# A change to a kernel

A Trainium2 kernel in Tile for eight cores. Each change is traced through the code before it is run; then its result is given, and at the end why.

## The inputs

From the reference program:

~~~python
kernel_name = 'mk_sandwich_d1_jaxref_r4_1c79d3'
~~~

The reference program's inputs, by name, type and shape, before any split over the cores:

~~~text
L0_attn_hidden_states: bfloat16 [4, 1024, 256]
L0_attn_Wq: bfloat16 [256, 256]
L0_attn_Wk: bfloat16 [256, 256]
L0_attn_fc1_w: bfloat16 [16, 1]
L0_attn_fc1_b: bfloat16 [16]
L0_attn_fc2_w: bfloat16 [256, 16]
L0_attn_fc2_b: bfloat16 [256]
L0_ffn_gate_w: bfloat16 [256, 8]
L0_ffn_gate_b: bfloat16 [8]
L0_ffn_w1: bfloat16 [8, 256, 1024]
L0_ffn_b1: bfloat16 [8, 1024]
L0_ffn_w2: bfloat16 [8, 1024, 256]
L0_ffn_b2: bfloat16 [8, 256]
~~~

## The kernel

This version passes the check below. Parts that the changes do not touch are left out, as marked.

~~~python
import numpy as np
import ml_dtypes
import concourse.bass as bass
from concourse import mybir
F32 = mybir.dt.float32
F16 = mybir.dt.float16
I32 = mybir.dt.int32
BF = mybir.dt.bfloat16
U32 = mybir.dt.uint32
AF = mybir.ActivationFunctionType
OP = mybir.AluOpType
EPS = 1e-5
# ... lines 13 to 43 left out
    io = np.zeros((128, 16), np.float32)
    io[:, 0:8] = np.arange(8)[None]
    io[:, 8:16] = np.arange(128)[:, None] + 128 * np.arange(8)[None]
    raw = np.concatenate([np.ascontiguousarray(iota).view(np.int16), io.view(np.int16)], axis=1)
    return dyn, mats, np.ascontiguousarray(raw).view(ml_dtypes.bfloat16)
def kernel(tc, ins, outs):
    nc = tc.nc
    x = ins["L0_attn_hidden_states"]
    out = outs[0]
    wq, wk = ins["L0_attn_Wq"], ins["L0_attn_Wk"]
    fc1w, fc1b = ins["L0_attn_fc1_w"], ins["L0_attn_fc1_b"]
    fc2w, fc2b = ins["L0_attn_fc2_w"], ins["L0_attn_fc2_b"]
    gw, gb = ins["L0_ffn_gate_w"], ins["L0_ffn_gate_b"]
    w1, b1, w2, b2 = ins["L0_ffn_w1"], ins["L0_ffn_b1"], ins["L0_ffn_w2"], ins["L0_ffn_b2"]
    ET = mybir.EngineType
    dyn_np, mats_np, raw_np = _consts()
    dyn_d = nc.inline_tensor(dyn_np, name="c_dyn")
    mats_d = nc.inline_tensor(mats_np, name="c_mats")
    raw_d = nc.inline_tensor(raw_np, name="c_raw")
    pid = nc.sync.partition_id()
    c = nc.sync.snap(pid % 2)
    import contextlib
    with contextlib.ExitStack() as es:
        P = es.enter_context(tc.sbuf_pool(name="pers", bufs=1))
        att = contextlib.ExitStack()
        W = att.enter_context(tc.sbuf_pool(name="work", bufs=2))
        def st(shape, dt, name):
            return P.tile(shape, dt, name=name)
        xg4 = [st([128, 2, 2, 256], BF, f"x{h}") for h in range(2)]
        xv = x[0].rearrange("(i two p) d -> two p i d", two=2, p=128)
        for h in range(2):
            for o in range(2):
                src = xv[bass.ds(c, 1)] if o == 0 else xv[bass.ds(1 - c, 1)]
                nc.sync.dma_start(out=xg4[h][:, :, o, :], in_=src[0, :, 2 * h : 2 * h + 2, :])
        def xtile(j):
            return xg4[j // 4][:, (j % 4) // 2, j % 2]
        cst = st([128, 384], BF, "cst")
        nc.scalar.dma_start(out=cst[:], in_=mats_d[:, :])
        ident, UT, ONE = cst[:, 0:128], cst[:, 128:256], cst[:, 256:384]
        wqk = st([128, 2, 2, 256], BF, "wqk")
        nc.scalar.dma_start(out=wqk[:, 0], in_=wk[:, :].rearrange("(h p) d -> p h d", p=128))
        nc.scalar.dma_start(out=wqk[:, 1], in_=wq[:, :].rearrange("(h p) d -> p h d", p=128))
        dyn = st([128, 2304], BF, "dyn")
        nc.sync.dma_start(out=dyn[:], in_=dyn_d[:, :, :][bass.ds(c, 1)][0])
        maskt = dyn[:, 0:256]
        cs = dyn[:, 256:2304].rearrange("p (k j q) -> p k j q", k=2, q=128)
        fw = st([128, 2, 113], BF, "fw")
        nc.gpsimd.memset(fw[:], 0.0)
        fws = st([128, 2, 17], BF, "fws")
        nc.gpsimd.dma_start(out=fws[:, :, 0:16], in_=fc2w[:, :].rearrange("(h p) k -> p h k", p=128))
        nc.gpsimd.dma_start(out=fws[:, :, 16:17], in_=fc2b[:].rearrange("(h p k) -> p h k", p=128, k=1))
        gwt = st([128, 2, 8], BF, "gwt")
        nc.gpsimd.dma_start(out=gwt[:], in_=gw[:, :].rearrange("(h p) e -> p h e", p=128))
        f1 = st([128, 2, 16], BF, "f1")
        nc.gpsimd.dma_start(out=f1[:, 0], in_=fc1w[:, :].rearrange("a b -> b a").partition_broadcast(128))
        nc.gpsimd.dma_start(out=f1[:, 1], in_=fc1b[:].partition_broadcast(128))
        gbt = st([128, 8], BF, "gbt")
        nc.gpsimd.dma_start(out=gbt[:], in_=gb[:].partition_broadcast(128))
        b1r = st([80, 128], BF, "b1r")
        nc.gpsimd.dma_start(out=b1r[0:64], in_=b1[:, :].rearrange("e (f p) -> (e f) p", p=128))
        nc.gpsimd.dma_start(out=b1r[64:80], in_=b2[:, :].rearrange("e (h p) -> (e h) p", p=128))
        w1t = [st([128, 2, 1024], BF, f"w1t{e}") for e in range(8)]
        w2t = [st([128, 8, 256], BF, f"w2t{e}") for e in range(8)]
        raw = st([128, 544], BF, "raw")
        for e in range(8):
            nc.sync.dma_start(out=w1t[e][:], in_=w1[e].rearrange("(h p) f -> p h f", p=128))
            nc.sync.dma_start(out=w2t[e][:], in_=w2[e].rearrange("(f p) d -> p f d", p=128))
            if e == 0:
                nc.sync.dma_start(out=raw[:], in_=raw_d[:, :])
        iota = raw[:, 0:512].bitcast(F16)
        iot = raw[:, 512:544].bitcast(F32)
        io8 = iot[:, 0:8]
        mhalf = st([128, 8], F32, "mhalf")
        nc.gpsimd.memset(mhalf[:], -0.5)
        H = [st([128, 113], BF, f"H{i}") for i in range(4)]
        for i in range(4):
            nc.vector.memset(H[i][:], 0.0)
            nc.vector.memset(H[i][:, 64:65], 1.0)
            nc.vector.memset(H[i][:, 112:113], 1.0)
        Fm = st([113, 264], BF, "Fm")
# ... lines 124 to 137 stand in the diff
        qT = [st([128, 2, 256], BF, f"qT{g}") for g in range(2)]
        xoT = st([128, 2, 512], BF, "xoT")
        rawx = st([128, 4, 8], F32, "rawx")
        nG = st([128, 8], F32, "nG")
        oacc = [st([128, 1], F32, f"oacc{i}") for i in range(4)]
        x1 = [st([128, 256], F32, f"x1{i}") for i in range(4)]
        hib = st([128, 4, 256], BF, "hib")
        c2 = st([128, 4], F32, "c2")
        lg = [st([128, 8], F32, f"lg{i}") for i in range(4)]
        mx = st([128, 4, 8], F32, "mx")
        mi = st([128, 4, 8], U32, "mi")
        b1c = st([128, 80], F32, "b1c")
        b2c = b1c[:, 64:80]
# ... lines 151 to 157 stand in the diff
                    for ih in range(2):
                        nc.tensor.transpose(
                            pt[:, ih, dh * 128 : (dh + 1) * 128],
                            wqk[:, k, dh, ih * 128 : (ih + 1) * 128],
# ... lines 162 to 197 stand in the diff
                        )
                nc.scalar.copy(out=xnT[p // 2][:, :, (p % 2) * 256 : (p % 2 + 1) * 256], in_=pt[:])
            kr, qr = {}, {}
            def kproj(g):
                kr[g] = W.tile([128, 2, 512], BF, name="kr")
                for dh in range(2):
                    pk = PS.tile([128, 512], F32, name="pk", tag="pj")
                    for ih in range(2):
                        nc.tensor.matmul(
                            pk[:], wT[0][:, ih, dh * 128 : (dh + 1) * 128], xnT[g][:, ih],
                            start=(ih == 0), stop=(ih == 1),
                        )
                    nc.scalar.copy(out=kr[g][:, dh], in_=pk[:])
            def qproj(g):
                qr[g] = W.tile([128, 2, 256], BF, name="qr")
                pk = PS.tile([128, 2, 256], F32, name="pk", tag="pj")
                for dh in range(2):
                    for ih in range(2):
                        own = xnT[g][:, ih].rearrange("p (i two q) -> p i two q", two=2, q=128)[:, :, 0, :]
                        nc.tensor.matmul(
                            pk[:, dh], wT[1][:, ih, dh * 128 : (dh + 1) * 128], own,
                            start=(ih == 0), stop=(ih == 1),
                        )
                nc.scalar.copy(out=qr[g][:], in_=pk[:])
            def rope(dst, src, cosap, sinap, shape):
                a = W.tile([128] + shape, BF, name="ra", tag="ra%d" % len(shape))
                b = W.tile([128] + shape, BF, name="rb", tag="rb%d" % len(shape))
                nc.vector.tensor_mul(out=a[:], in0=src, in1=cosap)
                nc.vector.tensor_mul(out=b[:], in0=src, in1=sinap)
                nc.vector.tensor_sub(out=dst[:, 0], in0=a[:, 0], in1=b[:, 1])
                nc.vector.tensor_add(out=dst[:, 1], in0=a[:, 1], in1=b[:, 0])
            def krope(g):
                t = [
                    cs[:, k, 4 * g : 4 * g + 4, :].rearrange("p j q -> p (j q)").unsqueeze(1).to_broadcast([128, 2, 512])
                    for k in range(2)
                ]
                rope(kT[g][:], kr[g][:], t[0], t[1], [2, 512])
            def qrope(g):
                t = [
                    cs[:, k].rearrange("p (i two) q -> p i two q", two=2)[:, 2 * g : 2 * g + 2, 0, :]
                    .unsqueeze(1).to_broadcast([128, 2, 2, 128])
                    for k in range(2)
# ... lines 240 to 254 stand in the diff
            krope(0)
# ... lines 256 to 263 stand in the diff
            nc.tensor.transpose(pf[:, 256:336], b1r[:], cst[0:80, 0:80])
            nc.scalar.copy(out=Fm[0:65, 0:256], in_=pf[0:65, 0:256])
            nc.scalar.copy(out=b1c[:], in_=pf[:, 256:336])
            px = PS.tile([128, 2, 512], BF, name="px", tag="tp")
            for i in range(4):
                for h in range(2):
                    nc.tensor.transpose(
                        px[:, h, i * 128 : (i + 1) * 128], xtile(2 * i)[:, h * 128 : (h + 1) * 128], ident
                    )
            nc.scalar.copy(out=xoT[:], in_=px[:])
            pg0 = PS.tile([128, 64], F32, name="pg0", tag="pj")
            for h in range(2):
                nc.tensor.matmul(pg0[0:113, 0:8], fw[:, h], gwt[:, h], start=(h == 0), stop=(h == 1))
            for h in range(2):
                nc.tensor.matmul(pg0[:, 8:16], ONE, gwt[:, h], start=(h == 0), stop=(h == 1))
            for i in range(4):
                for h in range(2):
                    nc.tensor.matmul(
                        pg0[:, 16 + 8 * i : 24 + 8 * i], xoT[:, h, i * 128 : (i + 1) * 128], gwt[:, h],
                        start=(h == 0), stop=(h == 1),
                    )
            nc.scalar.copy(out=Fm[0:65, 256:264], in_=pg0[0:65, 0:8])
            fhi = st([113, 8], BF, "fhi")
            nc.scalar.copy(out=fhi[96:113], in_=pg0[96:113, 0:8])
            krope(1)
            nc.vector.tensor_sub(out=Fm[96:113, 256:264], in0=pg0[96:113, 0:8], in1=fhi[96:113])
            nc.scalar.activation(out=nG[:], in_=pg0[:, 8:16], func=AF.Copy, scale=-1.0)
            nc.scalar.copy(out=rawx[:].rearrange("p i e -> p (i e)"), in_=pg0[:, 16:48])
            qrope(1)
            def score(i):
                nfull = 256 * i + 256
                ps = PS.tile([128, 1024], F32, name="ps", tag="sc")
                for b0 in range(0, nfull, 512):
                    n = min(512, nfull - b0)
                    last = b0 + n == nfull
                    for dh in range(2):
                        nc.tensor.matmul(
                            ps[:, b0 : b0 + n], qT[i // 2][:, dh, (i % 2) * 128 : (i % 2 + 1) * 128],
                            kT[b0 // 512][:, dh, 0:n], start=(dh == 0), stop=(dh == 1),
                        )
                        if last and dh == 0:
                            nc.tensor.matmul(
                                ps[:, 256 * i : 256 * i + 256], ident, maskt, start=False, stop=False,
                                skip_group_check=True,
                            )
                ex = W.tile([128, 1024], BF, name="ex")
                nc.scalar.activation(
                    out=ex[:, :nfull], in_=ps[:, :nfull], func=AF.Exp, scale=1.0 / 16, accum_out=oacc[i][:]
                )
            py = {}
            def fc(i):
                ht = W.tile([128, 16], F32, name="ht")
                nc.vector.scalar_tensor_tensor(
                    out=ht[:], in0=f1[:, 0], scalar=oacc[i][:, 0:1], in1=f1[:, 1], op0=OP.mult, op1=OP.add
                )
                nc.vector.tensor_scalar_max(out=H[i][:, 0:16], in0=ht[:], scalar1=0.0)
                nc.vector.scalar_tensor_tensor(
                    out=H[i][:, 32:48], in0=ht[:], scalar=0.0, in1=H[i][:, 0:16], op0=OP.max, op1=OP.subtract
                )
                nc.vector.tensor_copy(out=H[i][:, 96:112], in_=H[i][:, 0:16])
                ph = PS.tile([113, 128], BF, name="ph", tag="tp")
# ... lines 325 to 430 stand in the diff
                skip_runtime_bounds_check_because=why,
            )
            return vs
        sh = {}
        for eng, et in ((nc.vector, ET.DVE), (nc.tensor, ET.PE), (nc.scalar, ET.Activation)):
            ns = load8(et, 0, 1, 512, "counts of 512 tokens, clamped to at least 1")
            srs = [eng.shape_register(e) for e in range(8)]
            for g in range(2):
                eng.move_shape(srs[4 * g : 4 * g + 4], [[(1, n)] for n in ns[4 * g : 4 * g + 4]])
            sh[et] = srs
        shV, shP, shA = sh[ET.DVE], sh[ET.PE], sh[ET.Activation]
        PT = st([128, 8, 512], BF, "PT")
        rows = st([128, 2, 512], F16, "rows")
        wrow = st([128, 2, 512], BF, "wrow")
        with tc.psum_pool(name="psB", bufs=2) as PS, tc.manual_schedule(
            engines={ET.PE, ET.Activation, ET.DVE}
        ):
            Pm, xg, hT, py, pg = {}, {}, {}, {}, {}
            def onehot(e):
                Pm[e] = W.tile([128, 4, 512], BF, name="Pm")
                for i in range(4):
                    nc.vector.tensor_scalar(
                        out=Pm[e][:, i].shape_from_register(shV[e]), in0=iota.shape_from_register(shV[e]),
                        scalar1=r1[:, i, e : e + 1], scalar2=None, op0=OP.is_equal,
                    )
            def gather(e, h):
                if h == 0:
                    xg[e] = W.tile([128, 2, 512], BF, name="xg")
                p = PS.tile([128, 512], F32, name="pg", tag="g", bufs=2)
                for i in range(4):
                    nc.tensor.matmul(
                        p[:].shape_from_register(shP[e]), hib[:, i, h * 128 : (h + 1) * 128],
                        Pm[e][:, i].shape_from_register(shP[e]), start=(i == 0), stop=(i == 3),
                    )
                nc.vector.tensor_copy(
                    out=xg[e][:, h].shape_from_register(shV[e]), in_=p[:].shape_from_register(shV[e])
                )
            def ffn1(e, f):
                if f == 0:
                    hT[e] = W.tile([128, 8, 512], BF, name="hT")
                p = PS.tile([128, 512], F32, name="phh", tag="h", bufs=4)
                for h in range(2):
                    nc.tensor.matmul(
                        p[:].shape_from_register(shP[e]), w1t[e][:, h, f * 128 : (f + 1) * 128],
                        xg[e][:, h].shape_from_register(shP[e]), start=(h == 0), stop=(h == 1),
                    )
                nc.scalar.activation(
                    out=hT[e][:, f].shape_from_register(shA[e]), in_=p[:].shape_from_register(shA[e]),
                    func=AF.Gelu, bias=b1c[:, e * 8 + f : e * 8 + f + 1],
                )
            def ffn2(e, f):
                if f == 0:
                    py[e] = [PS.tile([128, 512], F32, name="pyy", tag="y", bufs=2) for _ in range(2)]
                for h in range(2):
                    nc.tensor.matmul(
                        py[e][h][:].shape_from_register(shP[e]), w2t[e][:, f, h * 128 : (h + 1) * 128],
                        hT[e][:, f].shape_from_register(shP[e]), start=(f == 0), stop=(f == 7),
                    )
            def store(e):
                ye = yes[e % 2]
                for h in range(2):
                    nc.vector.tensor_scalar_add(
                        out=ye[:, h].shape_from_register(shV[e]), in0=py[e][h][:].shape_from_register(shV[e]),
                        scalar1=b2c[:, e * 2 + h : e * 2 + h + 1],
                    )
                nc.vector.tensor_copy(out=yT[:, :, bass.ds(bases[e], 512)], in_=ye[:])
            ab = {}
            def scatter_eq(q):
                ab[q] = W.tile([128, 2, 512], BF, name="ab", bufs=8)
                nc.vector.tensor_scalar(
                    out=ab[q][:], in0=rows[:], scalar1=iot[:, 8 + q : 9 + q], scalar2=None, op0=OP.is_equal
                )
                nc.gpsimd.tensor_mul(out=ab[q][:], in0=ab[q][:], in1=wrow[:])
            def scatter_add(q):
                nc.vector.tensor_add(out=PT[:, q], in0=ab[q][:, 0], in1=ab[q][:, 1])
            onehot(0)
            onehot(1)
            for h in range(2):
                gather(0, h)
            sr = st([128, 4, 8], F32, "sr")
            nc.vector.tensor_add(out=sr[:], in0=rk[:], in1=base[:].unsqueeze(1).to_broadcast([128, 4, 8]))
            sk = st([128, 2, 4, 8], F32, "sk")
            nc.vector.tensor_mul(
                out=sk[:], in0=oh[:], in1=sr[:].unsqueeze(1).to_broadcast([128, 2, 4, 8])
            )
            s16 = st([128, 2, 4], F32, "s16")
            nc.vector.tensor_reduce(out=s16[:], in_=sk[:], axis=mybir.AxisListType.X, op=OP.add)
            s16h = st([128, 2, 4], F16, "s16h")
            nc.vector.tensor_copy(out=s16h[:], in_=s16[:])
            wth = st([128, 2, 4], BF, "wth")
            nc.vector.tensor_copy(out=wth[:], in_=wt[:].rearrange("p i k -> p k i"))
            bases = load8(ET.DVE, 1, 0, 1024, "a sum of counts of at most 1024 picks")
            for e in range(9):
                for f in range(8):
                    if e < 8:
                        ffn1(e, f)
                    if e > 0:
                        ffn2(e - 1, f)
                    if e < 7 and f in (1, 3):
                        gather(e + 1, f // 2)
                    if e == 0 and f in (4, 6):
                        for src, dst in ((s16h, rows), (wth, wrow)):
                            k = f // 2 - 2
                            p = PS.tile([128, 512], F32, name="pyy", tag="y", bufs=2)
                            for i in range(4):
                                nc.tensor.matmul(
                                    p[:, i * 128 : (i + 1) * 128], src[:, k, i : i + 1].to_broadcast([128, 128]),
                                    ident, start=True, stop=True,
                                )
                            nc.vector.tensor_copy(out=dst[:, k], in_=p[:])
                    if f == 4 and e + 2 < 8:
                        onehot(e + 2)
                if 0 < e < 5:
                    scatter_eq(2 * e - 2)
                    scatter_eq(2 * e - 1)
                if 4 < e:
                    scatter_add(2 * e - 10)
                    scatter_add(2 * e - 9)
                if e > 0:
                    store(e - 1)
        yq = st([128, 8, 256], BF, "yq")
        fin = st([128, 4, 256], BF, "fin")
        every = st([128, 8, 4, 256], BF, "every")
        with tc.psum_pool(name="psC", bufs=2) as PS, tc.manual_schedule(
            engines={ET.PE, ET.Activation, ET.DVE, ET.Pool}
        ):
            for q in range(8):
                pq = PS.tile([128, 256], BF, name="pq", bufs=4)
                for h in range(2):
                    nc.tensor.transpose(pq[:, h * 128 : (h + 1) * 128], yT[:, h, q * 128 : (q + 1) * 128], ident)
                if q % 2:
# ... lines 562 to 594 stand in the diff
                every[:].rearrange("p r i d -> p r (i d)"), fin[:].rearrange("p i d -> p (i d)"),
                remote_sem=recv, repeat="R p f -> S p R f",
            )
            cc.wait_inc(recv, inc, acquire=[every[:]])
        ov = out[:, :, :].rearrange("b (i two p) d -> b two p i d", two=2, p=128)
        for r in range(8):
            nc.sync.dma_start(out=ov[r // 2, r % 2], in_=every[:, r])
~~~

## The check

Each version is built for the chip and then run in the instruction-level simulator with its race detector on. The run must end, and the outputs must be finite and agree with the reference within bounds. A version can fail by a data race, a semaphore race, a deadlock, NaN or inf, wrong values, a read of memory that it has not written, or a refusal by the build. The simulator fills memory that was never written with NaN and refuses most reads of bytes that still belong to an earlier tile. Tile gives a tile its slot at its first write; tiles of one tag take their slots in the order in which the code first writes them, while other ready work may be reordered; a deadlock over slots is found when the kernel is built.

## Change 1, to the kernel above

~~~diff
--- before.py
+++ after.py
@@ -124,14 +124,21 @@
         nc.vector.memset(Fm[:], 0.0)
         onesf = st([128, 8], F32, "onesf")
         nc.vector.memset(onesf[:], 1.0)
-        dummy = st([128, 1], F32, "dummy")
-        nc.vector.memset(dummy[:], 0.0)
+        epst = st([128, 1], F32, "epst")
+        nc.vector.memset(epst[:], EPS)
         yT = st([128, 2, 1536], BF, "yT")
         yes = [st([128, 2, 512], BF, f"ye{k}") for k in range(2)]
-        def rstd(out_ap, var_ap, n, name):
-            ve = W.tile([128, n], F32, name=name + "ve")
-            nc.gpsimd.tensor_scalar_add(out=ve[:], in0=var_ap, scalar1=EPS)
-            nc.gpsimd.tensor_tensor(out=out_ap, in0=ve[:], in1=mhalf[:, 0:n], op=OP.pow)
+        nc.vector.memset(yes[0][:], 0.0)
+        nc.vector.memset(yes[1][:], 0.0)
+        def rstd(out_ap, var_ap, n, name, pool):
+            t = pool.tile([128, n], F32, name=name + "ln", bufs=4)
+            nc.scalar.activation(out=t[:], in_=var_ap, func=AF.Ln, bias=epst[:, 0:1])
+            nc.scalar.activation(out=out_ap, in_=t[:], func=AF.Exp, scale=-0.5)
+        def junk(n):
+            for _ in range(n):
+                nc.tensor.matmul(
+                    jk[:], ident, wqk[:, 0].rearrange("p h d -> p (h d)"), start=True, stop=True
+                )
         xnT = [st([128, 2, 512], BF, f"xnT{g}") for g in range(2)]
         wT = [st([128, 2, 256], BF, f"wT{k}") for k in range(2)]
         kT = [st([128, 2, 512], BF, f"kT{g}") for g in range(2)]
@@ -151,7 +158,7 @@
         with tc.psum_pool(name="psA", bufs=2) as PS, tc.manual_schedule(
             engines={ET.PE, ET.Activation, ET.DVE, ET.Pool}
         ):
-            nc.scalar.activation(out=dummy[:], in_=dummy[:], func=AF.Exp)
+            nc.scalar.preload_act_table_set("natural_log_exp_and_others")
             for k in range(2):
                 pt = PS.tile([128, 2, 256], BF, name="pt", tag="tp")
                 for dh in range(2):
@@ -162,36 +169,27 @@
                             ident,
                         )
                 nc.scalar.copy(out=wT[k][:], in_=pt[:])
-            nc.gpsimd.memset(yes[0][:], 0.0)
             mvs, rs = {}, {}
             def ln1_stats(p):
                 mv = W.tile([128, 2, 2], F32, name="l1mv", bufs=4)
+                s6 = W.tile([128, 2, 6], F32, name="l1s6", bufs=4)
                 for t in range(2):
-                    s6 = W.tile([128, 6], F32, name="l1s6", bufs=4)
-                    nc.vector.bn_stats(out=s6[:], in_=xtile(2 * p + t))
-                    nc.vector.bn_aggr(out=mv[:, t], in_=s6[:])
+                    nc.vector.bn_stats(out=s6[:, t], in_=xtile(2 * p + t))
+                for t in range(2):
+                    nc.vector.bn_aggr(out=mv[:, t], in_=s6[:, t])
                 r = W.tile([128, 2], F32, name="l1r", bufs=4)
-                rstd(r[:], mv[:, :, 1], 2, "l1")
+                rstd(r[:], mv[:, :, 1], 2, "l1", W)
                 mvs[p], rs[p] = mv, r
             def ln1_apply(p):
                 mv, r = mvs[p], rs[p]
                 pt = PS.tile([128, 2, 256], BF, name="ptx", tag="tp")
                 for t in range(2):
                     xn = W.tile([128, 256], BF, name="xn", bufs=4)
-                    if t == 0:
-                        nm = W.tile([128, 1], F32, name="l1nm", bufs=4)
-                        nc.gpsimd.tensor_scalar(
-                            out=nm[:], in0=mv[:, t, 0:1], scalar1=r[:, t : t + 1], scalar2=-1.0,
-                            op0=OP.mult, op1=OP.mult,
-                        )
-                        nc.scalar.activation(
-                            out=xn[:], in_=xtile(2 * p + t), func=AF.Identity, scale=r[:, t : t + 1], bias=nm[:, 0:1]
-                        )
-                    else:
-                        nc.vector.tensor_scalar(
-                            out=xn[:], in0=xtile(2 * p + t), scalar1=mv[:, t, 0:1], scalar2=r[:, t : t + 1],
-                            op0=OP.subtract, op1=OP.mult,
-                        )
+                    eng = nc.gpsimd if t == 1 else nc.vector
+                    eng.tensor_scalar(
+                        out=xn[:], in0=xtile(2 * p + t), scalar1=mv[:, t, 0:1], scalar2=r[:, t : t + 1],
+                        op0=OP.subtract, op1=OP.mult,
+                    )
                     for h in range(2):
                         nc.tensor.transpose(
                             pt[:, h, t * 128 : (t + 1) * 128], xn[:, h * 128 : (h + 1) * 128], ident
@@ -240,15 +238,15 @@
                 ]
                 v = lambda ap: ap.rearrange("p h (i q) -> p h i q", q=128)
                 rope(v(qT[g][:]), v(qr[g][:]), t[0], t[1], [2, 2, 128])
-            for p in range(4):
-                ln1_stats(p)
-                if p:
-                    ln1_apply(p - 1)
-            nc.gpsimd.tensor_copy(out=fw[:, :, 0:16], in_=fws[:, :, 0:16])
-            nc.gpsimd.tensor_copy(out=fw[:, :, 32:48], in_=fws[:, :, 0:16])
-            nc.gpsimd.tensor_copy(out=fw[:, :, 96:112], in_=fws[:, :, 0:16])
-            nc.gpsimd.tensor_copy(out=fw[:, :, 64:65], in_=fws[:, :, 16:17])
-            nc.gpsimd.tensor_copy(out=fw[:, :, 112:113], in_=fws[:, :, 16:17])
+            jk = PS.tile([128, 512], F32, name="jk", tag="sc")
+            junk(7)
+            ln1_stats(0)
+            ln1_stats(1)
+            ln1_apply(0)
+            ln1_stats(2)
+            ln1_apply(1)
+            ln1_stats(3)
+            ln1_apply(2)
             kproj(0)
             qproj(0)
             ln1_apply(3)
@@ -256,8 +254,11 @@
             qrope(0)
             kproj(1)
             qproj(1)
-            nc.gpsimd.memset(yes[1][:], 0.0)
-            nc.gpsimd.memset(yT[:], 0.0)
+            nc.gpsimd.tensor_copy(out=fw[:, :, 0:16], in_=fws[:, :, 0:16])
+            nc.gpsimd.tensor_copy(out=fw[:, :, 32:48], in_=fws[:, :, 0:16])
+            nc.gpsimd.tensor_copy(out=fw[:, :, 96:112], in_=fws[:, :, 0:16])
+            nc.gpsimd.tensor_copy(out=fw[:, :, 64:65], in_=fws[:, :, 16:17])
+            nc.gpsimd.tensor_copy(out=fw[:, :, 112:113], in_=fws[:, :, 16:17])
             pf = PS.tile([128, 384], BF, name="pf", tag="tp")
             for h in range(2):
                 nc.tensor.transpose(pf[0:113, h * 128 : (h + 1) * 128], fw[:, h], ident)
@@ -325,106 +326,124 @@
                 nc.tensor.transpose(ph[:], H[i][:], ident)
                 HT = W.tile([113, 128], BF, name="HT")
                 nc.vector.tensor_copy(out=HT[:], in_=ph[:])
-                py[i] = PS.tile([128, 264], F32, name="py", tag="pj")
+                py[i] = PS.tile([128, 264], F32, name="py", tag="tp" if i == 2 else "pj")
                 nc.tensor.matmul(py[i][:], HT[:], Fm[:], start=True, stop=True)
-            def mid(i):
-                s6 = W.tile([128, 6], F32, name="s6a")
-                mv = W.tile([128, 2], F32, name="mva")
-                r2 = W.tile([128, 1], F32, name="r2")
+            r2, r3, mva, mvb, lx = {}, {}, {}, {}, {}
+            def mid1(i):
+                s6 = W.tile([128, 6], F32, name="s6a", bufs=4)
+                mva[i] = W.tile([128, 2], F32, name="mva", bufs=4)
+                r2[i] = W.tile([128, 1], F32, name="r2", bufs=4)
                 nc.vector.bn_stats(out=s6[:], in_=py[i][:, 0:256])
-                nc.vector.bn_aggr(out=mv[:], in_=s6[:])
-                rstd(r2[:], mv[:, 1:2], 1, "l2")
-                nc.vector.scalar_tensor_tensor(
-                    out=x1[i][:], in0=py[i][:, 0:256], scalar=r2[:, 0:1], in1=xtile(2 * i), op0=OP.mult, op1=OP.add
+                nc.vector.bn_aggr(out=mva[i][:], in_=s6[:])
+                nc.gpsimd.scalar_tensor_tensor(
+                    out=r2[i][:], in0=mva[i][:, 1:2], scalar=EPS, in1=mhalf[:, 0:1], op0=OP.add, op1=OP.pow
+                )
+            def mid2(i):
+                nc.vector.scalar_tensor_tensor(
+                    out=x1[i][:], in0=py[i][:, 0:256], scalar=r2[i][:, 0:1], in1=xtile(2 * i), op0=OP.mult, op1=OP.add
                 )
                 nc.gpsimd.tensor_scalar(
-                    out=c2[:, i : i + 1], in0=mv[:, 0:1], scalar1=r2[:, 0:1], scalar2=-1.0, op0=OP.mult, op1=OP.mult
-                )
-                s6b = W.tile([128, 6], F32, name="s6b")
-                mvb = W.tile([128, 2], F32, name="mvb")
-                r3 = W.tile([128, 1], F32, name="r3")
-                lx = W.tile([128, 8], F32, name="lx")
+                    out=c2[:, i : i + 1], in0=mva[i][:, 0:1], scalar1=r2[i][:, 0:1], scalar2=-1.0,
+                    op0=OP.mult, op1=OP.mult,
+                )
+                s6b = W.tile([128, 6], F32, name="s6b", bufs=4)
+                mvb[i] = W.tile([128, 2], F32, name="mvb", bufs=4)
+                r3[i] = W.tile([128, 1], F32, name="r3", bufs=4)
+                lx[i] = W.tile([128, 8], F32, name="lx", bufs=4)
+                nc.vector.scalar_tensor_tensor(
+                    out=lx[i][:], in0=py[i][:, 256:264], scalar=r2[i][:, 0:1], in1=rawx[:, i], op0=OP.mult, op1=OP.add
+                )
                 nc.vector.bn_stats(out=s6b[:], in_=x1[i][:])
-                nc.vector.bn_aggr(out=mvb[:], in_=s6b[:])
-                rstd(r3[:], mvb[:, 1:2], 1, "l3")
-                nc.vector.scalar_tensor_tensor(
-                    out=lx[:], in0=py[i][:, 256:264], scalar=r2[:, 0:1], in1=rawx[:, i], op0=OP.mult, op1=OP.add
-                )
-                nc.vector.scalar_tensor_tensor(
-                    out=lx[:], in0=nG[:], scalar=mvb[:, 0:1], in1=lx[:], op0=OP.mult, op1=OP.add
-                )
-                nc.vector.scalar_tensor_tensor(
-                    out=lg[i][:], in0=lx[:], scalar=r3[:, 0:1], in1=gbt[:], op0=OP.mult, op1=OP.add
-                )
-                nm = W.tile([128, 1], F32, name="nm3")
+                nc.vector.bn_aggr(out=mvb[i][:], in_=s6b[:])
+                rstd(r3[i][:], mvb[i][:, 1:2], 1, "l3", W)
+                nc.vector.scalar_tensor_tensor(
+                    out=lx[i][:], in0=nG[:], scalar=mvb[i][:, 0:1], in1=lx[i][:], op0=OP.mult, op1=OP.add
+                )
+            def mid3(i):
+                nc.vector.scalar_tensor_tensor(
+                    out=lg[i][:], in0=lx[i][:], scalar=r3[i][:, 0:1], in1=gbt[:], op0=OP.mult, op1=OP.add
+                )
+                nm = W.tile([128, 1], F32, name="nm3", bufs=4)
                 nc.gpsimd.tensor_scalar(
-                    out=nm[:], in0=mvb[:, 0:1], scalar1=r3[:, 0:1], scalar2=-1.0, op0=OP.mult, op1=OP.mult
-                )
-                nc.scalar.activation(
-                    out=hib[:, i], in_=x1[i][:], func=AF.Identity, scale=r3[:, 0:1], bias=nm[:, 0:1]
+                    out=nm[:], in0=mvb[i][:, 0:1], scalar1=r3[i][:, 0:1], scalar2=-1.0, op0=OP.mult, op1=OP.mult
                 )
                 nc.vector.max(out=mx[:, i], in_=lg[i][:])
                 nc.vector.max_index(out=mi[:, i], in_max=mx[:, i], in_values=lg[i][:])
+                nc.scalar.activation(
+                    out=hib[:, i], in_=x1[i][:], func=AF.Identity, scale=r3[i][:, 0:1], bias=nm[:, 0:1]
+                )
             score(0)
             score(1)
             fc(0)
             score(2)
             fc(1)
-            mid(0)
+            mid1(0)
             score(3)
             fc(2)
-            mid(1)
+            mid1(1)
+            mid2(0)
             fc(3)
-            mid(2)
-            mid(3)
+            mid1(2)
+            mid2(1)
+            mid1(3)
+            mid3(0)
+            mid2(2)
+            mid3(1)
+            mid2(3)
+            mid3(2)
+            mid3(3)
+            jk = PS.tile([128, 512], F32, name="jk", tag="sc")
+            junk(12)
         att.close()
         W = es.enter_context(tc.sbuf_pool(name="workB", bufs=2))
-        mif = st([128, 4, 2], F32, "mif")
-        nc.vector.tensor_copy(out=mif[:], in_=mi[:, :, 0:2])
-        oh = st([128, 2, 4, 8], F32, "oh")
-        for k in range(2):
+        with tc.psum_pool(name="psR", bufs=1) as PS, tc.manual_schedule(
+            engines={ET.PE, ET.Activation, ET.DVE, ET.Pool}
+        ):
+            mif = st([128, 4, 2], F32, "mif")
+            nc.vector.tensor_copy(out=mif[:], in_=mi[:, :, 0:2])
+            oh = st([128, 2, 4, 8], F32, "oh")
             nc.vector.tensor_tensor(
-                out=oh[:, k], in0=io8.unsqueeze(1).to_broadcast([128, 4, 8]),
-                in1=mif[:, :, k : k + 1].to_broadcast([128, 4, 8]), op=OP.is_equal,
+                out=oh[:], in0=io8.unsqueeze(1).unsqueeze(1).to_broadcast([128, 2, 4, 8]),
+                in1=mif[:].rearrange("p i k -> p k i").unsqueeze(3).to_broadcast([128, 2, 4, 8]), op=OP.is_equal,
             )
-        mask = st([128, 4, 8], BF, "mask")
-        nc.vector.tensor_add(out=mask[:], in0=oh[:, 0], in1=oh[:, 1])
-        dd = st([128, 4], F32, "dd")
-        nc.vector.tensor_sub(out=dd[:], in0=mx[:, :, 1], in1=mx[:, :, 0])
-        ee = st([128, 4, 2], F32, "ee")
-        nc.scalar.activation(out=ee[:, :, 1], in_=dd[:], func=AF.Exp)
-        nc.scalar.activation(out=dummy[:], in_=dummy[:], func=AF.Gelu)
-        wt = st([128, 4, 2], F32, "wt")
-        r1 = st([128, 4, 8], F32, "r1")
-        regs = st([1, 2, 8], I32, "regs")
-        with tc.psum_pool(name="psR", bufs=1) as PS:
-            ptot = PS.tile([128, 8], F32, name="ptot")
-            for i in range(4):
-                nc.tensor.matmul(ptot[:], ONE, mask[:, i], start=(i == 0), stop=(i == 3))
-            prk = PS.tile([128, 4, 8], F32, name="prk")
-            for i in range(4):
-                for j in range(i + 1):
-                    nc.tensor.matmul(
-                        prk[:, i], UT if j == i else ONE, mask[:, j], start=(j == 0), stop=(j == i)
-                    )
-            tot = st([128, 8], F32, "tot")
-            nc.vector.tensor_copy(out=tot[:], in_=ptot[:])
-            nc.vector.tensor_scalar_max(out=regs[:, 0], in0=tot[0:1], scalar1=1.0)
-            rk = st([128, 4, 8], F32, "rk")
-            nc.vector.tensor_copy(out=rk[:], in_=prk[:])
-            nc.vector.scalar_tensor_tensor(
-                out=r1[:], in0=prk[:], scalar=1.0, in1=mask[:], op0=OP.add, op1=OP.mult
-            )
-            cum = st([128, 8], F32, "cum")
-            nc.vector.tensor_tensor_scan(
-                out=cum[:], data0=onesf[:], data1=tot[:], initial=0.0, op0=OP.mult, op1=OP.add
-            )
-            base = st([128, 8], F32, "base")
-            nc.vector.tensor_sub(out=base[:], in0=cum[:], in1=tot[:])
-            nc.vector.tensor_copy(out=regs[:, 1], in_=base[0:1])
-        nc.vector.tensor_scalar_add(out=ee[:, :, 0], in0=ee[:, :, 1], scalar1=1.0)
-        nc.vector.reciprocal(out=wt[:, :, 0], in_=ee[:, :, 0])
-        nc.vector.tensor_mul(out=wt[:, :, 1], in0=wt[:, :, 0], in1=ee[:, :, 1])
+            mask = st([128, 4, 8], BF, "mask")
+            nc.vector.tensor_add(out=mask[:], in0=oh[:, 0], in1=oh[:, 1])
+            dd = st([128, 4], F32, "dd")
+            nc.vector.tensor_sub(out=dd[:], in0=mx[:, :, 1], in1=mx[:, :, 0])
+            ee = st([128, 4, 2], F32, "ee")
+            nc.scalar.activation(out=ee[:, :, 1], in_=dd[:], func=AF.Exp)
+            nc.scalar.preload_act_table_set("gelu_and_others")
+            wt = st([128, 4, 2], F32, "wt")
+            r1 = st([128, 4, 8], F32, "r1")
+            regs = st([1, 2, 8], I32, "regs")
+            if True:
+                ptot = PS.tile([128, 8], F32, name="ptot")
+                for i in range(4):
+                    nc.tensor.matmul(ptot[:], ONE, mask[:, i], start=(i == 0), stop=(i == 3))
+                prk = PS.tile([128, 4, 8], F32, name="prk")
+                for i in range(4):
+                    for j in range(i + 1):
+                        nc.tensor.matmul(
+                            prk[:, i], UT if j == i else ONE, mask[:, j], start=(j == 0), stop=(j == i)
+                        )
+                tot = st([128, 8], F32, "tot")
+                nc.vector.tensor_copy(out=tot[:], in_=ptot[:])
+                nc.vector.tensor_scalar_max(out=regs[:, 0], in0=tot[0:1], scalar1=1.0)
+                rk = st([128, 4, 8], F32, "rk")
+                nc.vector.tensor_copy(out=rk[:], in_=prk[:])
+                nc.vector.scalar_tensor_tensor(
+                    out=r1[:], in0=prk[:], scalar=1.0, in1=mask[:], op0=OP.add, op1=OP.mult
+                )
+                cum = st([128, 8], F32, "cum")
+                nc.vector.tensor_tensor_scan(
+                    out=cum[:], data0=onesf[:], data1=tot[:], initial=0.0, op0=OP.mult, op1=OP.add
+                )
+                base = st([128, 8], F32, "base")
+                nc.vector.tensor_sub(out=base[:], in0=cum[:], in1=tot[:])
+                nc.vector.tensor_copy(out=regs[:, 1], in_=base[0:1])
+            nc.vector.tensor_scalar_add(out=ee[:, :, 0], in0=ee[:, :, 1], scalar1=1.0)
+            nc.vector.reciprocal(out=wt[:, :, 0], in_=ee[:, :, 0])
+            nc.vector.tensor_mul(out=wt[:, :, 1], in0=wt[:, :, 0], in1=ee[:, :, 1])
         def load8(eng, which, lo, hi, why):
             _, vs = nc.values_load_multi_w_load_instructions(
                 regs[0:1, which, :], engines=(eng,), min_val=lo, max_val=hi,
@@ -562,33 +581,41 @@
                     nc.scalar.copy(out=yq[:, q], in_=pq[:])
                 else:
                     nc.vector.tensor_copy(out=yq[:, q], in_=pq[:])
-            def last(i, po):
-                s6 = W.tile([128, 6], F32, name="s64")
-                mv = W.tile([128, 2], F32, name="mv4")
-                r4 = W.tile([128, 1], F32, name="r4")
-                nm = W.tile([128, 1], F32, name="nm4")
-                z = W.tile([128, 256], F32, name="z")
-                nc.vector.bn_stats(out=s6[:], in_=po[:])
-                nc.vector.bn_aggr(out=mv[:], in_=s6[:])
-                ve = W.tile([128, 1], F32, name="ve4")
-                nc.gpsimd.tensor_scalar_add(out=ve[:], in0=mv[:, 1:2], scalar1=EPS)
-                nc.gpsimd.tensor_tensor(out=r4[:], in0=ve[:], in1=mhalf[:, 0:1], op=OP.pow)
-                nc.vector.scalar_tensor_tensor(
-                    out=z[:], in0=po[:], scalar=mv[:, 0:1], in1=r4[:].to_broadcast([128, 256]),
-                    op0=OP.subtract, op1=OP.mult,
-                )
-                nc.vector.scalar_tensor_tensor(
-                    out=fin[:, i], in0=x1[i][:], scalar=c2[:, i : i + 1], in1=z[:], op0=OP.add, op1=OP.add
-                )
-            po = {}
-            for i in range(4):
+            po, mv4, r4, z4 = {}, {}, {}, {}
+            def combine(i):
                 po[i] = PS.tile([128, 256], F32, name="po", bufs=4)
                 for q in range(8):
                     nc.tensor.matmul(
                         po[i][:], PT[:, q, i * 128 : (i + 1) * 128], yq[:, q], start=(q == 0), stop=(q == 7)
                     )
-            for i in range(4):
-                last(i, po[i])
+            def last1(i):
+                s6 = W.tile([128, 6], F32, name="s64", bufs=4)
+                mv4[i] = W.tile([128, 2], F32, name="mv4", bufs=4)
+                r4[i] = W.tile([128, 1], F32, name="r4", bufs=4)
+                nc.vector.bn_stats(out=s6[:], in_=po[i][:])
+                nc.vector.bn_aggr(out=mv4[i][:], in_=s6[:])
+                rstd(r4[i][:], mv4[i][:, 1:2], 1, "l4", W)
+                z4[i] = W.tile([128, 1], F32, name="z4", bufs=4)
+            def last2(i):
+                nc.vector.scalar_tensor_tensor(
+                    out=z4[i][:], in0=mv4[i][:, 0:1], scalar=r4[i][:, 0:1], in1=c2[:, i : i + 1],
+                    op0=OP.mult, op1=OP.subtract,
+                )
+                z = W.tile([128, 256], F32, name="z")
+                nc.vector.scalar_tensor_tensor(
+                    out=z[:], in0=po[i][:], scalar=r4[i][:, 0:1], in1=x1[i][:], op0=OP.mult, op1=OP.add
+                )
+                nc.vector.tensor_scalar(
+                    out=fin[:, i], in0=z[:], scalar1=z4[i][:, 0:1], scalar2=None, op0=OP.subtract
+                )
+            nc.scalar.preload_act_table_set("natural_log_exp_and_others")
+            combine(0)
+            last1(0)
+            for i in range(1, 4):
+                combine(i)
+                last1(i)
+                last2(i - 1)
+            last2(3)
         with tc.collective(replica_groups=[list(range(8))], shared_outs=[every[:]], sems=1) as cc:
             (recv,) = cc.sems
             inc = cc.remote_dma_broadcast_einops(
~~~

### Trace

1. The diff, in order:
   - Setup: `dummy` becomes `epst` (EPS). DVE memsets of `yes[0]` and `yes[1]` are added. `rstd` becomes ACT Ln then Exp. `junk(n)` writes `jk`.
   - psA start: a table preload replaces the dummy Exp.
   - LN1: the Pool memset of `yes[0]` goes. `s6` is [128,2,6]. Tile t=0 is normalised on DVE, t=1 on Pool.
   - Order: `jk` (tag "sc") and `junk(7)` come in. The `fw` copies move later. The Pool memsets of `yes[1]` and `yT` go.
   - `py[2]` moves to tag "tp". `mid` splits into `mid1`, `mid2`, `mid3`, with `bufs=4`. A second `jk` follows.
   - Routing moves into a manual schedule, and `oh` is made in one instruction.
   - Tail: `last` becomes `combine`, `last1`, `last2`.

2. Names. `dummy` had its two uses at the Exp and Gelu activations, and both lines are replaced. `junk` uses `jk` from the enclosing function, and `jk = PS.tile(...)` runs before each call. `rstd` now takes `pool`: LN1 and `mid2` pass the first W, and `last1` passes the W rebound to `workB`, so no closed pool is used. `epst` is written by `nc.vector.memset(epst[:], EPS)` ahead of every Ln.

3. Is `yT` read where nothing wrote? Its memset is gone. `store(e)` copies all 512 columns of `ye` to `yT[:, :, bass.ds(bases[e], 512)]`, and the reads are `q * 128 : (q + 1) * 128` for q=0..7, thus columns 0..1023. base[0]=0, so trip 0 covers 0..511. A count is at most 512, so base[e+1] ≤ base[e]+512 and no gap opens between trips, an expert with count 0 included. Top-2 picks of 512 tokens total 1024, so base[7]+count[7]=1024 ≤ base[7]+512, and the last trip reaches column 1023. The highest end is 1024+512=1536, the width of `yT`. Every column read is written.

4. Are those columns right and finite? `ye` is zeroed whole on DVE, and `store` writes the first n columns before copying 512. Columns past n hold zero or finite values of expert e-2. They fall at or beyond base[e+1], or beyond 1024, and the later stores overwrite those below 1024. With count 0 the clamp to 1 writes one spare column, overwritten likewise or lying past 1023. The lost memset did no other work.

5. PSUM tags of psA. "sc" is 4 KiB, two banks, times two; "tp" and "pj" are two banks each; the total is eight. The order in "sc" is jk, ps0, ps1, ps2, ps3, jk. ps1 needs the first jk finished, which is PE work only. ps2 needs exp(0), ps3 needs exp(1), and the second jk needs exp(2). Those Exps precede any `mid2` work in ACT's order, so none waits on something later.

6. Can "tp" or "pj" lock? The "pj" order is py0, py1, py3. py3 needs py0's last read, `lx[i]` in `mid2(0)`, which stands before `fc(3)`. On DVE `mid2(0)` waits for `r2[0]` from Pool, and Pool has the `mid1(0)` instruction ahead. The "tp" order is ph0, ph1, ph2, py2, ph3. py2 needs ph1's copy to `HT`, done in `fc(1)`, and ph3 needs ph2's copy, done in `fc(2)`. py2 itself is read until `mid2(2)`, with no later "tp" tile after ph3. No cycle.

7. Cross-engine order in the middle. DVE runs mid1(1), mid2(0), fc(3), mid1(2), mid2(1), mid1(3), mid3(0). ACT runs exp(3), then Ln/Exp of mid2(0), mid2(1), then the Identity of mid3(0), Ln/Exp of mid2(2), and so on. That Identity needs Pool's `nm`, which needs `r3[0]`, earlier on ACT. Pool has r2(0), r2(1), c2(0), r2(2), c2(1), r2(3), nm(0); each input comes from an instruction printed before it. The state tiles have four buffers for four i, so none is recycled while live.

8. LN1 order. ACT: Ln/Exp p0, Ln/Exp p1, copy of p0, Ln/Exp p2, copy p1, Ln/Exp p3, copy p2. Trip 0: DVE writes xn for t=0, Pool for t=1; both need `r` of p0, produced before ACT's copy 0. PE transposes follow and then the copy. `kproj(0)` needs p0 and p1 only. `xn` has four buffers for eight tiles, and trip 2 needs trip 0's transposes, earlier on PE. `fw` copies come after Pool's four normalisations and before `pf` reads `fw`. It closes.

9. Operands. Pool's `scalar_tensor_tensor` has SBUF inputs `mva` and `mhalf`, so the PSUM ban is kept; its add then pow are operations the replaced Pool instructions used singly. The Trainium skill does not say whether this combined form is accepted on Pool; a residual build risk. Pool's `tensor_scalar` takes two F32 pointer scalars, the same dtype as the Trainium skill's VectorE page asks of such pairs there. DVE reads at most one PSUM input: `py` or `po` beside SBUF `xtile`, `rawx`, `x1`.

10. `oh`: in1 is mif [128,4,2] rearranged to [128,2,4], then [128,2,4,1], broadcast over 8, free steps 1, 2, 0. in0 is io8 with steps 0, 0, 1. Three free dimensions each, as in `qrope`, whose broadcast cosine cannot merge either. oh[k,i,e] = (e == mif[i,k]), equal to the removed loop. The psR body keeps producers before consumers: mask, ptot, tot, rk, cum, base, regs.

11. Arithmetic. (var+EPS) to -0.5 equals exp(-0.5·ln(var+EPS)), and the argument is positive. The Trainium skill's ScalarE page puts Ln and Exp in one named set, `natural_log_exp_and_others`, and gives exp errors of some hundred ULP, near 1e-5 relative. In the tail, z4 = mean·r4 − c2 and fin = po·r4 + x1 − z4, equal to the removed x1 + c2 + (po − mean)·r4. `z4` is allocated in `last1` but first written in `last2` before its read.

12. Tail banks: `pq` four plus `po` four make eight. `last2(i-1)` follows `last1(i)`; DVE waits on ACT's Exp of i-1, whose input `mv4` was made earlier on DVE. ACT's `yq` copies precede them. Nothing closes a loop.

13. Forecast: the riskiest new access is the read of `yT` without its memset, closed by `bass.ds(bases[e], 512)` over contiguous bases. The slot orders and formulas hold on the printed lines. What remains is builder acceptance of the Pool form and the preload call. A pass is expected.

Verdict before the run: it passes the check (chance of passing: 77 in 100).

### Result

The version was refused by the build.

~~~text
ValueError: I-470: Engine Pool is invalid for TensorScalarPtr instruction. Must be DVE. A scalar_tensor_tensor runs only on the Vector engine (DVE), and the compiler refuses the program. Use nc.vector.scalar_tensor_tensor
~~~

## Trying a fix

The build refuses a `scalar_tensor_tensor` issued on Pool and says that this instruction runs only on DVE. The one printed call of that kind is the line that the change added in `mid1`: `nc.gpsimd.scalar_tensor_tensor(` with `out=r2[i][:]`, op0 add of EPS and op1 pow with `mhalf`. Step 9 named it as a residual build risk and left it open. The replaced `rstd` did the same arithmetic in two Pool instructions, `tensor_scalar_add` and `tensor_tensor` with `OP.pow`, which the passing version built with. The repair has to give `r2[i]` = (variance + EPS) to the power -0.5 in forms that Pool takes. Keeping it on Pool leaves the DVE and ACT orders of the change alone. Every other printed `scalar_tensor_tensor` is already on `nc.vector`.

~~~diff
--- before.py
+++ after.py
@@ -336,7 +336,7 @@
                 nc.vector.bn_stats(out=s6[:], in_=py[i][:, 0:256])
                 nc.vector.bn_aggr(out=mva[i][:], in_=s6[:])
-                nc.gpsimd.scalar_tensor_tensor(
-                    out=r2[i][:], in0=mva[i][:, 1:2], scalar=EPS, in1=mhalf[:, 0:1], op0=OP.add, op1=OP.pow
-                )
+                ve = W.tile([128, 1], F32, name="l2ve", bufs=4)
+                nc.gpsimd.tensor_scalar_add(out=ve[:], in0=mva[i][:, 1:2], scalar1=EPS)
+                nc.gpsimd.tensor_tensor(out=r2[i][:], in0=ve[:], in1=mhalf[:, 0:1], op=OP.pow)
             def mid2(i):
                 nc.vector.scalar_tensor_tensor(
~~~

Both Pool forms stood in the passing version with the same operand shapes, so this refusal goes. `ve` has four buffers for four values of i, 16 bytes of data per partition, and its only reader is the next Pool instruction, so no slot wait or cycle arises. What remains is a fault that the early refusal hid: acceptance of the preload call, the Pool normalisation with two pointer scalars, or the unzeroed `yT`. Chance of passing: 82 in 100.

The patched version passed the check.

The run confirms that the build takes the two Pool instructions and that no second fault lay behind the refusal for this check; the patched version was not run on a chip. The patch cures the fault and adds no order between engines. It gives up only the fused form: Pool runs two instructions per `mid1`, and `ve` takes a small tile. No other printed call needs mending.

## Why change 1 failed

The deciding rule is the builder's, and the message itself gives it: a `scalar_tensor_tensor` is accepted on the Vector engine alone, whatever its operations, shapes or operand memory. Before the change, `rstd` kept to that rule by issuing the add and the power to Pool as separate instructions of other forms. The lines left out belong to the kernel that passed the same build.

On a chip. The build refuses this version, so no program exists and nothing reaches a chip.

The trace in hindsight. Step 9 went wrong in its weighing. It found the line and called it "a residual build risk", yet supported it with "its add then pow are operations the replaced Pool instructions used singly". That support argues from the ALU operations, when the instruction form decides legality. The printed code held a hint, not proof: `rstd` spent two Pool instructions on this pair, while every older printed `scalar_tensor_tensor`, as in `fc` and `mid`, stood on `nc.vector`. Knowing the builder's engine rule settles the case from that one line.

Step 13 named the `yT` read, which step 3 had closed, as the riskiest new access. It listed builder acceptance of the Pool form only as what remained, and still expected a pass. The open question of instruction form deserved the first place. The patched version passed with the `yT` read and the preload call as the change left them.

Step 4 is loose in one place: columns of `ye` past n may also hold finite values of an older expert of that buffer, such as e-4, not only of e-2. Its conclusion stands.

To carry over. When a change issues a `scalar_tensor_tensor`, fused from other instructions or moved from another engine, check the instruction form against the engine, not only its operations and operand memory: the build accepts that form on the Vector engine alone.
